# Attention value buffers: one persistent pair shared by the linear and softmax phases, unpadded to nine columns per head, with zeroed PSUM numerator banks

A Trainium2 kernel in raw Bass, reviewed for correctness before it was run.

## The reference

~~~python
import numpy as np
import jax
import jax.numpy as jnp
def _softmax(x, axis=-1):
    return jax.nn.softmax(x, axis=axis)
def _gelu(x):
    return jax.nn.gelu(x, approximate=True)
def _silu(x):
    return jax.nn.silu(x)
def _sigmoid(x):
    return jax.nn.sigmoid(x)
def _layernorm(x, axis=-1, eps=1e-05):
    m = jnp.mean(x, axis=axis, keepdims=True)
    v = jnp.var(x, axis=axis, keepdims=True)
    return (x - m) / jnp.sqrt(v + eps)
def _scatter_add(tgt, idx, src, axis=0):
    return tgt.at[idx].add(src)
def _segment_sum(src, seg, n):
    return jax.ops.segment_sum(src, seg, n)
kernel_name = 'mk_adaln_d1_jaxref_r8_2bd802'
def setup_inputs(seed: int=0):
    np.random.seed(seed)
    _w = jnp.asarray
    def _L0_attn_setup():
        import jax, jax.numpy as jnp
        import numpy as np
        NUM_HEADS = 16
        LN_EPS = 1e-05
        FEAT_EPS = 0.0001
        key = jax.random.key(seed)
        ks = jax.random.split(key, 4)
        B, L, D = (2, 256, 128)
        scale = 0.02
        return {'x': jax.random.normal(ks[0], (B, L, D), dtype=jnp.float32), 'Wqkv': jax.random.normal(ks[1], (3 * D, D), dtype=jnp.float32) * scale, 'bqkv': jnp.zeros((3 * D,), dtype=jnp.float32), 'Wout': jax.random.normal(ks[2], (D, D), dtype=jnp.float32) * scale, 'bout': jnp.zeros((D,), dtype=jnp.float32), 'gamma': jnp.ones((D,), dtype=jnp.float32), 'beta': jnp.zeros((D,), dtype=jnp.float32)}
    _L0_attn_in = _L0_attn_setup()
    def _L0_ffn_setup():
        import jax, jax.numpy as jnp
        import numpy as np
        B, N, D, H, E = (4, 128, 128, 16, 8)
        DK = D // H
        HID = 4 * D
        EPS = 1e-05
        def _layernorm(x, w, b):
            m = jnp.mean(x, axis=-1, keepdims=True)
            v = jnp.mean(jnp.square(x - m), axis=-1, keepdims=True)
            return (x - m) * jax.lax.rsqrt(v + EPS) * w + b
        def _msa(x, w_qkv, w_proj):
            b, n, d = x.shape
            qkv = (x @ w_qkv).reshape(b, n, 3, H, DK)
            q = qkv[:, :, 0].transpose(0, 2, 1, 3)
            k = qkv[:, :, 1].transpose(0, 2, 1, 3)
            v = qkv[:, :, 2].transpose(0, 2, 1, 3)
            attn = jnp.einsum('bhnd,bhmd->bhnm', q, k) * (1.0 / np.sqrt(DK))
            attn = jax.nn.softmax(attn, axis=-1)
            y = jnp.einsum('bhnm,bhmd->bhnd', attn, v)
            y = y.transpose(0, 2, 1, 3).reshape(b, n, d)
            return y @ w_proj
        def _moe_mlp(x, gate_w, gate_b, w1, w2):
            b, n, d = x.shape
            xf = x.reshape(b * n, d)
            logits = xf @ gate_w + gate_b
            one_hot = jax.nn.one_hot(jnp.argmax(logits, axis=-1), E, dtype=xf.dtype)
            h = jax.nn.gelu(jnp.einsum('td,edh->teh', xf, w1), approximate=True)
            y = jnp.einsum('teh,ehd->ted', h, w2)
            out = jnp.einsum('te,ted->td', one_hot, y)
            return out.reshape(b, n, d)
        key = jax.random.key(seed)
        ks = jax.random.split(key, 8)
        s = 0.02
        return {'x': jax.random.normal(ks[0], (B, N, D), jnp.float32), 'ln1_w': jnp.ones((D,), jnp.float32), 'ln1_b': jnp.zeros((D,), jnp.float32), 'w_qkv': jax.random.normal(ks[1], (D, 3 * D), jnp.float32) * s, 'w_proj': jax.random.normal(ks[2], (D, D), jnp.float32) * s, 'ln2_w': jnp.ones((D,), jnp.float32), 'ln2_b': jnp.zeros((D,), jnp.float32), 'gate_w': jax.random.normal(ks[3], (D, E), jnp.float32) * s, 'gate_b': jnp.zeros((E,), jnp.float32), 'w1': jax.random.normal(ks[4], (E, D, HID), jnp.float32) * s, 'w2': jax.random.normal(ks[5], (E, HID, D), jnp.float32) * s}
    _L0_ffn_in = _L0_ffn_setup()
    _L0_c = _w((lambda *s: np.random.randn(*s).astype(np.float32) * 0.05)(8, 128))
    _L0_wmod = _w((lambda *s: np.random.randn(*s).astype(np.float32) * 0.05)(128, 6 * 128) * 128 ** (-0.5))
    _d = {'L0_attn_x': _L0_attn_in['x'], 'L0_attn_Wqkv': _L0_attn_in['Wqkv'], 'L0_attn_bqkv': _L0_attn_in['bqkv'], 'L0_attn_Wout': _L0_attn_in['Wout'], 'L0_attn_bout': _L0_attn_in['bout'], 'L0_attn_gamma': _L0_attn_in['gamma'], 'L0_attn_beta': _L0_attn_in['beta'], 'L0_ffn_ln1_w': _L0_ffn_in['ln1_w'], 'L0_ffn_ln1_b': _L0_ffn_in['ln1_b'], 'L0_ffn_w_qkv': _L0_ffn_in['w_qkv'], 'L0_ffn_w_proj': _L0_ffn_in['w_proj'], 'L0_ffn_ln2_w': _L0_ffn_in['ln2_w'], 'L0_ffn_ln2_b': _L0_ffn_in['ln2_b'], 'L0_ffn_gate_w': _L0_ffn_in['gate_w'], 'L0_ffn_gate_b': _L0_ffn_in['gate_b'], 'L0_ffn_w1': _L0_ffn_in['w1'], 'L0_ffn_w2': _L0_ffn_in['w2'], 'L0_c': _L0_c, 'L0_wmod': _L0_wmod}
    _x0 = _d['L0_attn_x']
    _d['L0_attn_x'] = jax.random.normal(jax.random.fold_in(jax.random.key(seed), 1), (8, 512, 128), dtype=_x0.dtype)
    del _x0
    return _d
def reference(L0_attn_x, L0_attn_Wqkv, L0_attn_bqkv, L0_attn_Wout, L0_attn_bout, L0_attn_gamma, L0_attn_beta, L0_ffn_ln1_w, L0_ffn_ln1_b, L0_ffn_w_qkv, L0_ffn_w_proj, L0_ffn_ln2_w, L0_ffn_ln2_b, L0_ffn_gate_w, L0_ffn_gate_b, L0_ffn_w1, L0_ffn_w2, L0_c, L0_wmod):
    def _L0_attn_ref(x, Wqkv, bqkv, Wout, bout, gamma, beta):
        import jax, jax.numpy as jnp
        import numpy as np
        NUM_HEADS = 16
        LN_EPS = 1e-05
        FEAT_EPS = 0.0001
        B, L, D = x.shape
        H = NUM_HEADS
        E = D // H
        qkv = x @ Wqkv.T + bqkv
        q, k, v = jnp.split(qkv, 3, axis=-1)
        q = q.reshape(B, L, H, E)
        k = k.reshape(B, L, H, E)
        v = v.reshape(B, L, H, E)
        q = (jax.nn.elu(q) + 1.0 + FEAT_EPS) / jnp.sqrt(jnp.asarray(E, q.dtype))
        k = jax.nn.elu(k) + 1.0 + FEAT_EPS
        kv = jnp.einsum('blhe,blhf->blhef', k, v)
        kv_cumsum = jnp.cumsum(kv, axis=1)
        k_cumsum = jnp.cumsum(k, axis=1)
        num = jnp.einsum('blhe,blhef->blhf', q, kv_cumsum)
        den = jnp.einsum('blhe,blhe->blh', q, k_cumsum)[..., None] + FEAT_EPS
        out = (num / den).reshape(B, L, D)
        out = out @ Wout.T + bout
        mu = jnp.mean(out, axis=-1, keepdims=True)
        var = jnp.var(out, axis=-1, keepdims=True)
        return (out - mu) / jnp.sqrt(var + LN_EPS) * gamma + beta
    def _L0_ffn_ref(x, ln1_w, ln1_b, w_qkv, w_proj, ln2_w, ln2_b, gate_w, gate_b, w1, w2):
        import jax, jax.numpy as jnp
        import numpy as np
        B, N, D, H, E = (4, 128, 128, 16, 8)
        DK = D // H
        HID = 4 * D
        EPS = 1e-05
        def _layernorm(x, w, b):
            m = jnp.mean(x, axis=-1, keepdims=True)
            v = jnp.mean(jnp.square(x - m), axis=-1, keepdims=True)
            return (x - m) * jax.lax.rsqrt(v + EPS) * w + b
        def _msa(x, w_qkv, w_proj):
            b, n, d = x.shape
            qkv = (x @ w_qkv).reshape(b, n, 3, H, DK)
            q = qkv[:, :, 0].transpose(0, 2, 1, 3)
            k = qkv[:, :, 1].transpose(0, 2, 1, 3)
            v = qkv[:, :, 2].transpose(0, 2, 1, 3)
            attn = jnp.einsum('bhnd,bhmd->bhnm', q, k) * (1.0 / np.sqrt(DK))
            attn = jax.nn.softmax(attn, axis=-1)
            y = jnp.einsum('bhnm,bhmd->bhnd', attn, v)
            y = y.transpose(0, 2, 1, 3).reshape(b, n, d)
            return y @ w_proj
        def _moe_mlp(x, gate_w, gate_b, w1, w2):
            b, n, d = x.shape
            xf = x.reshape(b * n, d)
            logits = xf @ gate_w + gate_b
            one_hot = jax.nn.one_hot(jnp.argmax(logits, axis=-1), E, dtype=xf.dtype)
            h = jax.nn.gelu(jnp.einsum('td,edh->teh', xf, w1), approximate=True)
            y = jnp.einsum('teh,ehd->ted', h, w2)
            out = jnp.einsum('te,ted->td', one_hot, y)
            return out.reshape(b, n, d)
        x = x + _msa(_layernorm(x, ln1_w, ln1_b), w_qkv, w_proj)
        x = x + _moe_mlp(_layernorm(x, ln2_w, ln2_b), gate_w, gate_b, w1, w2)
        return x
    x = L0_attn_x
    mod = (_silu(L0_c) @ L0_wmod).reshape(L0_c.shape[0], 6, 1, -1)
    sa, ca, ga, sb, cb, gb = (mod[:, 0], mod[:, 1], mod[:, 2], mod[:, 3], mod[:, 4], mod[:, 5])
    ga = (2 * (ga >= 0) - 1) * jnp.maximum(jnp.abs(ga), 0.25)
    gb = (2 * (gb >= 0) - 1) * jnp.maximum(jnp.abs(gb), 0.25)
    h = _layernorm(x, axis=-1) * (1 + ca) + sa
    x = x + ga * _L0_attn_ref(h, L0_attn_Wqkv, L0_attn_bqkv, L0_attn_Wout, L0_attn_bout, L0_attn_gamma, L0_attn_beta)
    h = _layernorm(x, axis=-1) * (1 + cb) + sb
    x = x + gb * _L0_ffn_ref(h, L0_ffn_ln1_w, L0_ffn_ln1_b, L0_ffn_w_qkv, L0_ffn_w_proj, L0_ffn_ln2_w, L0_ffn_ln2_b, L0_ffn_gate_w, L0_ffn_gate_b, L0_ffn_w1, L0_ffn_w2)
    return x
_drawn_inputs = setup_inputs
def setup_inputs(seed=0):
    import zlib
    import numpy as np
    out = dict(_drawn_inputs(seed))
    spreads = {'L0_attn_bqkv': (0.0, 0.1),
     'L0_attn_bout': (0.0, 0.1),
     'L0_attn_gamma': (1.0, 0.2),
     'L0_attn_beta': (0.0, 0.375),
     'L0_ffn_ln1_w': (1.0, 0.6),
     'L0_ffn_ln1_b': (0.0, 0.8),
     'L0_ffn_ln2_w': (1.0, 0.6),
     'L0_ffn_ln2_b': (0.0, 0.8),
     'L0_ffn_gate_b': (0.0, 0.691)}
    factors = {'L0_attn_Wqkv': 4.199,
     'L0_ffn_w_qkv': 8.0,
     'L0_ffn_w_proj': 8.0,
     'L0_ffn_gate_w': 4.675,
     'L0_ffn_w1': 4.294,
     'L0_ffn_w2': 4.208}
    for name, (base, spread) in spreads.items():
        noise = np.random.default_rng([zlib.crc32(name.encode()), seed]).standard_normal(out[name].shape)
        drawn = base * np.exp(spread * noise) if base else spread * noise
        out[name] = jnp.asarray(drawn.astype(out[name].dtype))
    for name, factor in factors.items():
        out[name] = (out[name] * factor).astype(out[name].dtype)
    return out
~~~

## The kernel before

This version passed the check below.

Parts that the change does not touch are left out, as marked.

~~~python
import concourse.bass as bass
from concourse import mybir
from contextlib import ExitStack
F32 = mybir.dt.float32
BF16 = mybir.dt.bfloat16
I32 = mybir.dt.int32
U32 = mybir.dt.uint32
ALU = mybir.AluOpType
ACT = mybir.ActivationFunctionType
AX = mybir.AxisListType.X
P = 128
B = 8
L = 512
D = 128
H = 16
E = D // H
C = L // P
T = B * C
NE = 8
HID = 4 * D
HC = HID // P
MT = T + NE - 1
G = 4
GH = H // G
VW = 32
S = H // 2
KR = 6 * E
LN_EPS = 1e-5
FEAT_EPS = 1e-4
NM = 6
Q_PART = (0, 0, 0, 1, 1, 2)
K_PART = (0, 1, 2, 0, 1, 0)
LIN_HALF = [(p // GH) % 2 for p in range(H)]
LIN_SLOT = [GH * (p // (2 * GH)) + p % GH for p in range(H)]
SOFT_HALF = [(p % GH) // 2 for p in range(H)]
SOFT_SLOT = [2 * (p // GH) + p % 2 for p in range(H)]
C_ID, C_CAUSAL, C_HMASK, C_BEFORE, C_ONES = 0, P, 2 * P, 2 * P + H, 3 * P + H
C_TILES = 4 * P + H
C_J = C_TILES + T
C_FIRST = C_J + MT
C_ALL = C_FIRST + NE
class Buffers:
    pass
def adaln_kernel(nc, x, wqkv, bqkv, wout, bout, gamma, beta, ln1_w, ln1_b, w_qkv, w_proj,
                 ln2_w, ln2_b, gate_w, gate_b, w1, w2, c_in, wmod, consts, out):
    k = Buffers()
    (k.x, k.wqkv, k.bqkv, k.wout, k.bout, k.gamma, k.beta,
     k.ln1_w, k.ln1_b, k.w_qkv, k.w_proj, k.ln2_w, k.ln2_b,
     k.gate_w, k.gate_b, k.w1, k.w2, k.c_in, k.wmod, k.consts, k.out) = (
        x, wqkv, bqkv, wout, bout, gamma, beta, ln1_w, ln1_b, w_qkv, w_proj, ln2_w, ln2_b,
        gate_w, gate_b, w1, w2, c_in, wmod, consts, out)
    top = ExitStack()
    with top:
        def sb(name, shape, dt=F32, ctx=top):
            return ctx.enter_context(nc.sbuf_tensor(name, shape, dt))
        k.bank = [top.enter_context(nc.psum_tensor(f"bank{i}", [P, 4 * P], F32)) for i in range(4)]
        k.pair = [top.enter_context(nc.psum_tensor(f"pair{i}", [P, 8 * P], F32)) for i in range(2)]
        k.bank += [k.pair[0][:, 0:512], k.pair[0][:, 512:1024], k.pair[1][:, 0:512], k.pair[1][:, 512:1024]]
        k.x_all = sb("x_all", [P, T * D])
        k.v_all = sb("v_all", [P, T * D])
        k.fq_all = sb("fq_all", [P, B * L])
        k.h_all = sb("h_all", [P, T * D])
        k.qs = [sb(f"q_stack{i}", [P, S, L], BF16) for i in range(2)]
        k.ks = [sb(f"k_stack{i}", [P, 2, S, L], BF16) for i in range(2)]
        k.s_stk = [top.enter_context(nc.semaphore(f"stacks{i}")) for i in range(2)]
        k.mod4 = sb("mod4", [P, 4 * B * D])
        k.gb_all = sb("gb_all", [P, B * D])
        k.G_OF, k.B_OF, k.CB_OF, k.SB_OF = 0, B * D, 2 * B * D, 3 * B * D
        k.cst = sb("cst", [P, C_ALL])
        k.ident = k.cst[:, C_ID:C_ID + P]
        k.causal = k.cst[:, C_CAUSAL:C_CAUSAL + P]
        k.hmask = k.cst[:, C_HMASK:C_HMASK + H]
        k.wlt = sb("wlt", [P, 3 * D])
        k.woutt = sb("woutt", [P, D])
        k.wsm = sb("wsm", [P, 3 * D])
        k.wproj = sb("wproj", [P, D])
        k.gatew = sb("gatew", [P, NE])
        k.bq2 = sb("bq2", [P, 4])
        k.lnw = sb("lnw", [P, 2])
        k.ca1t = sb("ca1t", [P, B])
        k.sat = sb("sat", [P, B])
        k.rows = sb("rows", [P, 4 * D])
        k.BV, k.BO, k.L2W, k.L2B = (k.rows[:, i * D:(i + 1) * D] for i in range(4))
        k.gateb = sb("gateb", [P, NE])
# ... lines 85 to 90 left out
        k.parts_dram = nc.dram_tensor("bf16_parts", [B, 6, P, L], BF16).ap()
        k.xs_dram = nc.dram_tensor("experts_in", [MT * P, D], F32).ap()
        k.ys_dram = nc.dram_tensor("experts_out", [MT * P, D], F32).ap()
# ... lines 94 to 100 left out
def setup_phase(nc, k):
    with ExitStack() as ctx:
        def sb(name, shape, dt=F32):
            return ctx.enter_context(nc.sbuf_tensor(name, shape, dt))
        def sem(name):
            return ctx.enter_context(nc.semaphore(name))
# ... lines 107 to 152 left out
        for z in range(2):
            for half in range(2):
# ... lines 155 to 157 left out
                loads.append((k.bq2[64 * half:64 * half + 64, z:z + 1], bias_of[half]))
        for p in range(0, H, GH):
            vrows = k.wqkv[2 * D:3 * D, :].rearrange("(j h e) d -> h j e d", h=2, e=E)
            loads.append((wl_raw[E * p:E * (p + GH), 2, :], vrows[LIN_HALF[p], LIN_SLOT[p]:LIN_SLOT[p] + GH]))
            for half in range(2):
                prow = k.w_proj.rearrange("(j h e) d -> h j e d", h=2, e=E)
                q = p + 2 * half
                loads.append((k.wproj[E * q:E * (q + 2), :], prow[half, SOFT_SLOT[q]:SOFT_SLOT[q] + 2]))
        NL = len(loads)
        with nc.Block() as block:
            @block.sync
            def _(sp):
                with nc.allow_non_contiguous_dma("columns of biases"):
                    for dst, src in loads:
                        sp.dma_start(dst, src).then_inc(s_w, 16)
                xv = k.x.rearrange("b (c p) d -> p (b c) d", p=P)
                for i in range(4):
                    sp.dma_start(k.tiles(k.x_all[:], T)[:, i * C * 2:(i + 1) * C * 2, :],
                                 xv[:, i * C * 2:(i + 1) * C * 2, :]).then_inc(s_x, 16)
                sp.wait_ge(s_z, 1)
                sp.dma_start(k.xs_dram.rearrange("(j p) d -> p j d", p=P), k.rep(zero[:], MT)).then_inc(s_zd, 16)
                sp.wait_ge(s_x, 64)
                sp.wait_ge(s_zd, 16)
            @block.gpsimd
            def _(pool):
                pool.memset(zero[:], 0.0).then_inc(s_z, 1)
                pool.memset(k.halfneg[:], -0.5)
                for u in range(2):
                    pool.memset(k.qs[u][:], 0.0).then_inc(s_z, 1)
                pool.wait_ge(s_v, 2)
                pool.wait_ge(s_z, 3)
                pool.memset(k.ks[1][32:64, 0], 1.0)
                pool.memset(k.ks[1][96:128, 1], 1.0)
            @block.scalar
            def _(act):
                act.wait_ge(s_w, 16 * NL)
                act.activation(c_exp[:], c_raw[:], ACT.Exp, scale=-1.0).then_inc(s_e, 1)
                for b in range(B):
                    act.wait_ge(s_m, b + 2)
                    act.activation(mraw[:, b, :], k.bank[b % 2][:], ACT.Copy).then_inc(s_me, 1)
            @block.tensor
            def _(pe):
                pe.wait_ge(s_w, 16 * NL)
                for z in range(3):
                    pe.transpose(k.bank[0][:, z * P:(z + 1) * P], wl_raw[:, z, :], k.ident).then_inc(s_t, 1)
                pe.wait_ge(s_v, 11)
                pe.transpose(k.bank[0][:, 3 * P:4 * P], wo_pos[:], k.ident).then_inc(s_t, 1)
                pe.transpose(k.bank[1][:, 0:B], c_silu[:], k.ident[0:B, 0:B]).then_inc(s_t, 1)
                pe.wait_ge(s_v, 17)
# ... lines 207 to 300 left out
STACK_LOADS = [(side, half, i) for i in range(3) for side in range(2) for half in range(2)]
N_STACK = len(STACK_LOADS) * 16
# ... lines 303 to 319 left out
def linear_prepare(nc, k):
    N = U4 * C
    with ExitStack() as ctx:
        def sb(name, shape, dt=F32):
            return ctx.enter_context(nc.sbuf_tensor(name, shape, dt))
        def sem(name):
            return ctx.enter_context(nc.semaphore(name))
# ... lines 327 to 343 left out
        with nc.Block() as block:
# ... lines 345 to 358 left out
            def _(dve):
                with dve.Fori(0, B // U4) as it:
# ... lines 361 to 403 left out
                    features(3)
            @block.gpsimd
            def _(pool):
                pool.sem_inc(s_p3, 2)
# ... lines 408 to 474 left out
                                             k.wlt[:, 2 * D:3 * D], start=True, stop=True)
                        last.then_inc(s_v, 1)
                    qk(2)
                    qk(3)
                    for u in range(U4):
                        pe.wait_ge(s_vc, it * U4 + u + 1)
                        pe.wait_ge(s_ph, it * 2 * U4 + 2 * u + 2)
                        for c in range(C):
                            last = pe.transpose(k.bank[u][:, c * P:(c + 1) * P], fk[:, u, c * P:(c + 1) * P], k.ident)
                        last.then_inc(s_kt, 1)
                    pe.wait_ge(s_kc, it * U4 + U4)
def linear_attend(nc, k):
    with ExitStack() as ctx:
        def sb(name, shape, dt=F32):
            return ctx.enter_context(nc.sbuf_tensor(name, shape, dt))
        def sem(name):
            return ctx.enter_context(nc.semaphore(name))
        qs, ks = k.qs, k.ks
        kt = [sb(f"b_kt{i}", [P, C * D]) for i in range(2)]
        vp = [sb(f"b_vp{i}", [P, C, H, VW]) for i in range(2)]
        am = sb("b_am", [P, 2, GH, P])
        spad = [sb(f"b_spad{i}", [P, C - 1, H * VW]) for i in range(2)]
        nt = sb("b_nt", [P, 2, G * P])
        den = sb("b_den", [P, 2, H])
        on = sb("b_on", [P, 2, D])
        ot = sb("b_ot", [P, 2, D])
        s_init, s_vp = sem("b_init"), sem("b_values")
        s_ktl = [sem(f"b_k_loaded{i}") for i in range(2)]
        s_at, s_am, s_sm, s_sp = sem("b_products"), sem("b_masked"), sem("b_state"), sem("b_state_masked")
        s_nm, s_nt, s_tr, s_de = sem("b_numerators"), sem("b_numerators_out"), sem("b_turned"), sem("b_denominators")
        s_rc, s_on, s_oT, s_oc = sem("b_reciprocals"), sem("b_normalised"), sem("b_output_turned"), sem("b_output_copied")
        s_y, s_yc = sem("b_projected"), sem("b_projected_out")
        b_at = [k.bank[0], k.bank[1]]
        b_nm = [k.bank[2], k.bank[3]]
        b_state, b_tr, b_ot, b_y = k.bank[4], k.bank[5], k.bank[6], k.bank[7]
        NU = C * G
        STATE_AT = (7, 10, 13)
        EPS = FEAT_EPS * E ** 0.5
        with nc.Block() as block:
            @block.gpsimd
            def _(pool):
                for u in range(2):
                    pool.memset(vp[u][:], 0.0).then_inc(s_init, 1)
                for u in range(2):
                    pool.memset(spad[u][:], 0.0).then_inc(s_init, 1)
                wait(pool, s_init, 4)
                for u in range(2):
                    pool.memset(vp[u][:, :, :, E:E + 1], 1.0).then_inc(s_init, 1)
            @block.sync
            def _(sp):
                for u in range(2):
                    sp.dma_start(kt[u][:], k.h_all[:, u * C * D:(u + 1) * C * D]).then_inc(s_ktl[u], 16)
                with sp.Fori(1, B // 2) as it:
                    for u in range(2):
                        sp.wait_ge(s_nm, it * (2 * NU) + (u - 1) * NU)
                        sp.dma_start(kt[u][:], k.h_all[:, bass.ds(it * (2 * C * D) + u * C * D, C * D)]).then_inc(s_ktl[u], 16)
                        for load in STACK_LOADS:
                            load_stack(sp, k, u, it * 2 + u, *load)
            @block.tensor
            def _(pe):
                def state(it, b, u, c):
                    if c == 0:
                        wait(pe, s_ktl[u], it * 16 + 16)
                        wait(pe, s_vp, b + 1)
                    wait(pe, s_sp, b * (C - 1) + c)
                    pe.matmul(b_state[:, 0:H * (E + 1)], kt[u][:, c * D:(c + 1) * D],
                              vp[u][:, c, :, 0:E + 1], start=(c == 0), stop=(c == C - 2),
                              skip_group_check=True).then_inc(s_sm, 1)
                def products(it, b, u, n):
                    c, g = n // G, n % G
                    if n == 0:
                        wait(pe, k.s_stk[u], it * N_STACK + N_STACK)
                    wait(pe, s_am, b * NU + n - 1)
                    for j in range(GH):
                        half, slot = LIN_HALF[GH * g + j], LIN_SLOT[GH * g + j]
                        last = pe.matmul(b_at[n % 2][:, j * P:(j + 1) * P],
                                         ks[u][:, half, slot, c * P:(c + 1) * P],
                                         qs[u][:, slot, c * P:(c + 1) * P],
                                         start=True, stop=True)
                    last.then_inc(s_at, 1)
                def numerators(b, u, n):
                    c, g = n // G, n % G
                    cols = slice(g * P, (g + 1) * P)
                    if g == 0:
                        wait(pe, s_nt, b * C + c - 1)
                    if c:
                        if g == 0:
                            wait(pe, s_sp, b * (C - 1) + c)
                        pe.matmul(b_nm[c % 2][:, cols], spad[u][:, c - 1, cols],
                                  k.fq_all[:, bass.ds(b * L + c * P, P)], start=True, stop=False,
                                  skip_group_check=True)
                    wait(pe, s_am, b * NU + n + 1)
                    for j in range(GH):
                        last = pe.matmul(b_nm[c % 2][VW * j:VW * (j + 1), cols], vp[u][:, c, GH * g + j, :],
                                         am[:, n % 2, j, :], start=(c == 0), stop=True,
                                         tile_position=(0, VW * j), skip_group_check=True)
                    last.then_inc(s_nm, 1)
                def turn(q, c):
                    wait(pe, s_nt, q + 1)
                    wait(pe, s_on, q)
                    for g in range(G):
                        last = pe.transpose(b_tr[:, g * P:(g + 1) * P], nt[:, c % 2, g * P:(g + 1) * P], k.ident)
                    last.then_inc(s_tr, 1)
                def turn_back(q, c):
                    wait(pe, s_on, q + 1)
                    wait(pe, s_oc, q)
                    pe.transpose(b_ot[:, 0:P], on[:, c % 2, :], k.ident).then_inc(s_oT, 1)
                def project(b, q, c):
                    wait(pe, s_oc, q + 1)
                    if c == 0:
                        wait(pe, s_yc, b)
                    pe.matmul(b_y[:, c * P:(c + 1) * P], ot[:, c % 2, :], k.woutt[:],
                              start=True, stop=True).then_inc(s_y, 1)
                def body(it, first, last):
                    for u in range(2):
                        b = it * 2 + u
                        first_b, last_b = first and u == 0, last and u == 1
                        for n in range(NU):
                            c, g = n // G, n % G
                            q = b * C + c
                            if n + 1 < NU:
                                products(it, b, u, n + 1)
                            elif not last_b:
                                products(it + u, b + 1, 1 - u, 0)
                            numerators(b, u, n)
                            if g == 0 and not (first_b and c < 2):
                                project(b, q - 2, (c - 2) % C)
                            if g == 1 and not (first_b and c == 0):
                                turn(q - 1, (c - 1) % C)
                            if g == 3 and not (first_b and c == 0):
                                turn_back(q - 1, (c - 1) % C)
                            if n in STATE_AT and not last_b:
                                state(it + u, b + 1, 1 - u, STATE_AT.index(n))
                wait(pe, s_init, 6)
                for c in range(C - 1):
                    state(0, 0, 0, c)
                products(0, 0, 0, 0)
                paired(pe, body)
                q = B * C - 1
                turn(q, C - 1)
                project(B - 1, q - 1, C - 2)
                turn_back(q, C - 1)
                project(B - 1, q, C - 1)
            @block.vector
            def _(dve):
                def masked(b, n):
                    wait(dve, s_at, b * NU + n + 1)
                    wait(dve, s_nm, b * NU + n - 1)
                    dve.tensor_tensor(am[:, n % 2, :, :], k.tiles(b_at[n % 2][:], GH), k.rep(k.causal, GH),
                                      ALU.mult).then_inc(s_am, 1)
                def state(b, u, c):
                    wait(dve, s_sm, b * (C - 1) + c + 1)
                    dve.tensor_tensor(spad[u][:, c, :].rearrange("p (h w) -> p h w", h=H)[:, :, 0:E + 1],
                                      b_state[:, 0:H * (E + 1)].rearrange("p (h w) -> p h w", h=H),
                                      k.hmask.unsqueeze(2).to_broadcast([P, H, E + 1]),
# ... lines 630 to 638 left out
                                      den[:, c % 2, :].unsqueeze(2).to_broadcast([P, H, E]),
                                      ALU.mult).then_inc(s_on, 1)
                def output(b):
                    wait(dve, s_y, b * C + C)
                    dve.tensor_tensor(k.tiles(k.v_all[:, bass.ds(b * (C * D), C * D)], C), k.tiles(b_y[:], C),
                                      k.rep(k.BO, C), ALU.add).then_inc(s_yc, 1)
                def body(it, first, last):
                    for u in range(2):
                        b = it * 2 + u
                        first_b, last_b = first and u == 0, last and u == 1
                        for n in range(NU):
                            c, g = n // G, n % G
                            masked(b, n)
                            if g == 2 and not (first_b and c == 0):
                                normalise(b * C + c - 1, (c - 1) % C)
                            if n == 5 and not first_b:
                                output(b - 1)
                            if n - 1 in STATE_AT and not last_b:
                                state(b + 1, 1 - u, STATE_AT.index(n - 1))
                wait(dve, s_init, 6)
                for c in range(C - 1):
                    state(0, 0, c)
                paired(dve, body)
                normalise(B * C - 1, C - 1)
                output(B - 1)
            @block.scalar
            def _(act):
                def values(b, u):
                    wait(act, s_nm, (b - 1) * NU)
                    act.activation(vp[u][:, :, :, 0:E], k.v_all[:, bass.ds(b * (C * D), C * D)]
                                   .rearrange("p (c h e) -> p c h e", c=C, h=H), ACT.Copy).then_inc(s_vp, 1)
                def numerators_out(q, c):
                    wait(act, s_nm, (q + 1) * G)
                    wait(act, s_tr, q - 1)
                    act.activation(nt[:, c % 2, :], b_nm[c % 2][:], ACT.Copy).then_inc(s_nt, 1)
                def output_out(q, c):
                    wait(act, s_oT, q + 1)
                    act.activation(ot[:, c % 2, :], b_ot[:, 0:P], ACT.Copy).then_inc(s_oc, 1)
                def body(it, first, last):
                    for u in range(2):
                        b = it * 2 + u
                        for c in range(C):
                            q = b * C + c
                            if c == 0 and not (last and u == 1):
                                values(b + 1, 1 - u)
                            numerators_out(q, c)
                            if not (first and u == 0 and c == 0):
                                output_out(q - 1, (c - 1) % C)
                wait(act, s_init, 6)
                values(0, 0)
                paired(act, body)
                output_out(B * C - 1, C - 1)
def softmax_prepare(nc, k):
    N = U4 * C
    with ExitStack() as ctx:
        def sb(name, shape, dt=F32):
            return ctx.enter_context(nc.sbuf_tensor(name, shape, dt))
        def sem(name):
            return ctx.enter_context(nc.semaphore(name))
        st = sb("c_st", [P, N, 6])
        mv = sb("c_mv", [P, 3, N, 2])
        ve = sb("c_ve", [P, N])
        rs = sb("c_rs", [P, 3, N])
        xn = sb("c_xn", [P, N * D])
        tmp = sb("c_tmp", [P, N * D])
        ht = sb("c_ht", [P, U4 * L])
        r1 = sb("c_r1", [P, 2, L])
        parts = sb("c_parts", [P, U4 * 6 * L], BF16)
# ... lines 707 to 712 left out
        with nc.Block() as block:
# ... lines 714 to 729 left out
            def _(dve):
                with dve.Fori(0, B // U4) as it:
# ... lines 732 to 754 left out
                    for u in range(U4):
                        for z in range(2):
# ... lines 757 to 759 left out
                            dve.tensor_tensor(r1[:, z, :], k.bank[4 + 2 * (u % 2) + z][:],
                                              part(parts, u, z, 0),
                                              ALU.subtract).then_inc(s_r1, 1)
            @block.gpsimd
            def _(pool):
                pool.sem_inc(s_p3, 2)
# ... lines 766 to 812 left out
                        last.then_inc(s_tr, 1)
                    for u in range(U4):
                        pe.wait_ge(s_ht, it * U4 + u + 1)
                        if u >= 2:
                            pe.wait_ge(s_r1, it * 2 * U4 + 2 * (u - 1))
                        for z in range(2):
                            pe.matmul(k.bank[4 + 2 * (u % 2) + z][:], k.wsm[:, z * D:(z + 1) * D],
                                      ht[:, u * L:(u + 1) * L], start=True, stop=True).then_inc(s_pj, 1)
                        for c in range(C):
                            last = pe.matmul(k.bank[u][:, c * P:(c + 1) * P], ht[:, u * L + c * P:u * L + (c + 1) * P],
                                             k.wsm[:, 2 * D:3 * D], start=True, stop=True)
                        last.then_inc(s_v, 1)
def softmax_attend(nc, k):
    with ExitStack() as ctx:
        def sb(name, shape, dt=F32):
            return ctx.enter_context(nc.sbuf_tensor(name, shape, dt))
        def sem(name):
            return ctx.enter_context(nc.semaphore(name))
        qs, ks = k.qs, k.ks
        vp = [sb(f"d_vp{i}", [P, C, H, VW]) for i in range(2)]
        mx = sb("d_mx", [P, 2, 4 * C])
        mt = sb("d_mt", [4 * C, 2, P], BF16)
        den = sb("d_den", [P, 2, H])
        on = sb("d_on", [P, 2, D])
        ot = sb("d_ot", [P, 2, D])
        nt = k.fq_all[:].rearrange("p (u g q) -> p u g q", u=2, g=G)
        pt = k.mod4[:].rearrange("p (r x f) -> p r x f", r=2, x=2)
        s_init, s_vp = sem("d_init"), sem("d_values")
        s_m, s_mr, s_mt, s_mc = sem("d_max_scores"), sem("d_maxima"), sem("d_maxima_turned"), sem("d_maxima_copied")
        s_row = [sem(f"d_maxima_rows{i}") for i in range(2)]
        s_zero = [sem(f"d_rows_cleared{i}") for i in range(2)]
        s_s, s_e, s_pv, s_ne = sem("d_scores"), sem("d_probs"), sem("d_values_summed"), sem("d_numerators_out")
        s_ft, s_fr, s_fo = sem("d_turned"), sem("d_reciprocals"), sem("d_normalised")
        s_fb, s_fe, s_fp, s_fh = sem("d_turned_back"), sem("d_output_copied"), sem("d_projected"), sem("d_y_ready")
        b_m, b_num, b_misc, b_s = [k.bank[0], k.bank[1]], k.bank[2], k.bank[3], k.pair
        NG = 2 * G
        SCALE = E ** -0.5
        with nc.Block() as block:
            @block.sync
            def _(sp):
# ... lines 853 to 857 left out
                        sp.dma_start(qs[u][r:r + 1, 2 * g:2 * g + 2, :], mt[8 * half:8 * half + 8, i % 2, :]).then_inc(s_row[i % 2], 16)
                def body(it, first, last):
                    for i in range(NG):
                        n = it * NG + i
                        u, g = i // G, i % G
                        if g < 2 and not (last and u == 1):
                            if g == 0:
                                wait(sp, s_pv, n * C)
                                for half in range(2):
                                    r = 64 * half + KR
                                    sp.dma_start(qs[1 - u][r:r + 1, :, :], qs[1 - u][r + 1:r + 2, :, :]).then_inc(s_zero[1 - u], 16)
                            for load in STACK_LOADS[6 * g:6 * g + 6]:
                                load_stack(sp, k, 1 - u, it * 2 + u + 1, *load)
                        if not (last and i == NG - 1):
                            rows(i + 1, n + 1)
                rows(0, 0)
                paired(sp, body)
            @block.gpsimd
            def _(pool):
                for u in range(2):
                    pool.memset(vp[u][:], 0.0).then_inc(s_init, 1)
                wait(pool, s_init, 2)
                for u in range(2):
                    pool.memset(vp[u][:, :, :, E:E + 1], 1.0).then_inc(s_init, 1)
                def body(it, first, last):
                    for u in range(2):
                        b = it * 2 + u
                        wait(pool, s_pv, (b - 1) * (G * C))
                        for c in range(C):
                            pool.tensor_copy(vp[u][:, c, :, 0:E],
                                             k.v_all[:, bass.ds(b * (C * D) + c * D, D)].rearrange("p (h e) -> p h e", h=H)
                                             ).then_inc(s_vp, 1)
                paired(pool, body)
            @block.tensor
            def _(pe):
                def max_scores(i, n, x):
                    u, g = (i // G) % 2, i % G
                    if g == 0 and x == 0:
                        wait(pe, k.s_stk[u], (n - i) * (N_STACK // NG) + (i // NG + 1 + B // 2) * N_STACK)
                        wait(pe, s_zero[u], (n - i) * (32 // NG) + (i // NG + u) * 32)
                    qt, jj, half = x // 4, x // 2 % 2, x % 2
                    slot = 2 * g + jj
                    wait(pe, s_mr, n * 16 + x - 1)
# ... lines 901 to 905 left out
                    pe.transpose(b_misc[0:4 * C, 0:P], mx[:, i % 2, :], k.ident).then_inc(s_mt, 1)
                def scores(i, n, kt, x):
                    u, g = i // G, i % G
                    if kt == 0 and x == 0:
                        wait(pe, s_row[i % 2], (n - i % 2) * 16 + 32)
                    wait(pe, s_e, n * 8 + 2 * kt + x - 1)
                    for half in range(2):
                        slot = 2 * g + x
                        last = pe.matmul(b_s[x][:, half * L:(half + 1) * L], ks[u][:, half, slot, kt * P:(kt + 1) * P],
                                         qs[u][:, slot, :], start=True, stop=True)
                    last.then_inc(s_s, 1)
                def values(i, n, kt):
                    u, g = (i // G) % 2, i % G
                    wait(pe, s_e, n * 8 + 2 * kt + 2)
                    if kt == 0:
                        wait(pe, s_ne, n)
                        if g == 0:
                            wait(pe, s_vp, n * 1 + C)
                    for q in range(GH):
                        last = pe.matmul(b_num[VW * q:VW * (q + 1), :], vp[u][:, kt, GH * g + q, :],
                                         pt[:, kt % 2, q % 2, (q // 2) * L:(q // 2 + 1) * L],
                                         start=(kt == 0), stop=(kt == C - 1), tile_position=(0, VW * q),
                                         skip_group_check=True)
                    last.then_inc(s_pv, 1)
                def finish(i, n, step, turns):
                    u, c = (i // G + 1) % 2, i % G
                    f = n - G
                    if step == 0:
                        wait(pe, s_ne, n - c)
                        wait(pe, s_fh, f)
                        if turns:
                            wait(pe, s_mc, n + 2)
                        for g in range(G):
                            last = pe.transpose(b_misc[:, g * P:(g + 1) * P], nt[:, u, g, c * P:(c + 1) * P], k.ident)
                        last.then_inc(s_ft, 1)
                    elif step == 1:
                        wait(pe, s_fo, f + 1)
                        pe.transpose(b_misc[:, 0:P], on[:, c % 2, :], k.ident).then_inc(s_fb, 1)
                    else:
                        wait(pe, s_fe, f + 1)
                        pe.matmul(b_misc[:, 0:P], ot[:, c % 2, :], k.wproj[:], start=True, stop=True).then_inc(s_fp, 1)
                def body(it, first, last):
                    for i in range(NG):
                        n = it * NG + i
                        ahead = not (last and i + 2 >= NG)
                        behind = not (first and i < G)
                        for kt in range(C):
                            for x in range(2):
                                if ahead:
                                    max_scores(i + 2, n + 2, 4 * kt + x)
                                scores(i, n, kt, x)
                            if ahead:
                                max_scores(i + 2, n + 2, 4 * kt + 2)
                            if kt:
                                values(i, n, kt - 1)
                            elif not (first and i == 0):
                                values(i - 1, n - 1, C - 1)
                            if ahead:
                                max_scores(i + 2, n + 2, 4 * kt + 3)
                            if kt == 0 and not (last and i + 1 >= NG):
                                turn_maxima(i + 1, n + 1)
                            if kt and behind:
                                finish(i, n, kt - 1, not (last and i == NG - 1))
                wait(pe, s_init, 4)
                for n in range(2):
                    for x in range(16):
                        max_scores(n, n, x)
                turn_maxima(0, 0)
                paired(pe, body)
                values(NG - 1, B * G - 1, C - 1)
                for c in range(C):
                    for step in range(3):
                        finish(c, B * G + c, step, False)
            @block.vector
            def _(dve):
                def maximum(i, n, x):
                    qt, jj, half = x // 4, x // 2 % 2, x % 2
                    col = half * 8 + jj * 4 + qt
                    wait(dve, s_m, n * 16 + x + 1)
                    dve.reduce_max(mx[:, i % 2, col:col + 1], b_m[x % 2][:], AX).then_inc(s_mr, 1)
                def normalise(i, n):
                    c, f = i % G, n - G
                    heads = b_misc[:].rearrange("p (h w) -> p h w", h=H)
# ... lines 989 to 995 left out
                    wait(dve, s_fp, f + 1)
                    y = k.h_all[:, bass.ds(f * D, D)]
                    dve.tensor_tensor(y, y, b_misc[:, 0:P], ALU.add).then_inc(s_fh, 1)
                def body(it, first, last):
                    for i in range(NG):
                        n = it * NG + i
                        ahead = not (last and i + 2 >= NG)
                        behind = not (first and i < G)
                        for kt in range(C):
                            if ahead:
                                maximum(i + 2, n + 2, 4 * kt)
                                maximum(i + 2, n + 2, 4 * kt + 1)
                            if kt == 0 and not (first and i <= G):
                                add(i - 1, n - 1)
                            if kt == 2 and behind:
                                normalise(i, n)
                            if ahead:
                                maximum(i + 2, n + 2, 4 * kt + 2)
                                maximum(i + 2, n + 2, 4 * kt + 3)
                for n in range(2):
                    for x in range(16):
                        maximum(n, n, x)
                paired(dve, body)
                add(NG - 1, B * G - 1)
                for c in range(C):
                    normalise(c, B * G + c)
                    add(c, B * G + c)
            @block.scalar
            def _(act):
                def probs(i, n, kt, x):
                    wait(act, s_s, n * 8 + 2 * kt + x + 1)
                    if x == 0:
                        wait(act, s_pv, n * C + kt - 1)
                    act.activation(pt[:, kt % 2, x, :], b_s[x][:], ACT.Exp, scale=SCALE).then_inc(s_e, 1)
                def maxima_out(i, n):
                    wait(act, s_mt, n + 1)
                    wait(act, s_row[i % 2], (n - i % 2) * 16)
                    act.activation(mt[:, i % 2, :], b_misc[0:4 * C, 0:P], ACT.Copy, scale=-1.0).then_inc(s_mc, 1)
                def output_out(i, n):
                    wait(act, s_fb, n - G + 1)
                    act.activation(ot[:, i % 2, :], b_misc[:, 0:P], ACT.Copy).then_inc(s_fe, 1)
                def numerators_out(i, n):
                    wait(act, s_pv, n * C + C)
                    act.activation(nt[:, (i // G) % 2, i % G, :], b_num[:], ACT.Copy).then_inc(s_ne, 1)
                def body(it, first, last):
                    for i in range(NG):
# ... lines 1042 to 1056 left out
def route_phase(nc, k):
    with ExitStack() as ctx:
        def sb(name, shape, dt=F32):
            return ctx.enter_context(nc.sbuf_tensor(name, shape, dt))
# ... lines 1061 to 1069 left out
def gate(nc, k):
    N = U4 * C
    with ExitStack() as ctx:
        def sb(name, shape, dt=F32):
            return ctx.enter_context(nc.sbuf_tensor(name, shape, dt))
        def sem(name):
            return ctx.enter_context(nc.semaphore(name))
# ... lines 1077 to 1087 left out
        with nc.Block() as block:
# ... lines 1089 to 1096 left out
            def _(dve):
                with dve.Fori(0, B // U4) as it:
# ... lines 1099 to 1113 left out
                    dve.wait_ge(s_cp, it * U4 + U4)
            @block.gpsimd
            def _(pool):
                with pool.Fori(0, B // U4) as it:
# ... lines 1118 to 1143 left out
def sort_tokens(nc, k):
    with ExitStack() as ctx:
        def sb(name, shape, dt=F32):
            return ctx.enter_context(nc.sbuf_tensor(name, shape, dt))
        def sem(name):
            return ctx.enter_context(nc.semaphore(name))
# ... lines 1150 to 1164 left out
        FIRST = k.cst[:, C_FIRST:C_FIRST + NE]
        STARTS = k.cst[:, C_TILES:C_TILES + T]
        INDEX = k.cst[:, C_J:C_J + MT]
# ... lines 1168 to 1171 left out
        with nc.Block() as block:
# ... lines 1173 to 1232 left out
            def _(pe):
                pe.wait_ge(s_oh, 1)
                pe.matmul(k.bank[0][:, 0:T * NE], k.cst[:, C_BEFORE:C_BEFORE + P], flat(oh[:]), start=True, stop=True)
                pe.matmul(k.bank[1][:, 0:T * NE], k.cst[:, C_ONES:C_ONES + P], flat(oh[:]),
                          start=True, stop=True).then_inc(s_pr, 1)
            @block.gpsimd
            def _(pool):
                pool.wait_ge(s_slot, 1)
# ... lines 1241 to 1245 left out
def run_experts(nc, k):
    with ExitStack() as ctx:
        def sb(name, shape, dt=F32):
            return ctx.enter_context(nc.sbuf_tensor(name, shape, dt))
        def sem(name):
            return ctx.enter_context(nc.semaphore(name))
# ... lines 1252 to 1264 left out
        ITS = MT // R3
# ... lines 1266 to 1346 left out
def add_experts(nc, k):
    with ExitStack() as ctx:
        def sem(name):
            return ctx.enter_context(nc.semaphore(name))
        s_g = [sem(f"h_gathered{b}") for b in range(B)]
        s_y, s_m, s_o, s_out = sem("h_summed"), sem("h_gated"), sem("h_ready"), sem("h_stored")
        with nc.Block() as block:
            @block.gpsimd
            def _(pool):
                for t in range(T):
# ... lines 1357 to 1360 left out
            def _(dve):
                for b in range(B):
                    cols = slice(b * C * D, (b + 1) * C * D)
                    m = k.tiles(k.v_all[:, cols], C)
                    dve.wait_ge(s_g[b], 16 * C)
                    dve.tensor_tensor(m, m, k.tiles(k.h_all[:, cols], C), ALU.add).then_inc(s_y, 1)
                    dve.wait_ge(s_y, b + 1)
                    dve.tensor_tensor(m, m, k.rep(k.gb_all[:, b * D:(b + 1) * D], C), ALU.mult).then_inc(s_m, 1)
                    dve.wait_ge(s_m, b + 1)
                    dve.tensor_tensor(m, m, k.tiles(k.x_all[:, cols], C), ALU.add).then_inc(s_o, 1)
            @block.sync
            def _(sp):
# ... lines 1373 to 1377 left out
_INS = ['L0_attn_x', 'L0_attn_Wqkv', 'L0_attn_bqkv', 'L0_attn_Wout', 'L0_attn_bout', 'L0_attn_gamma', 'L0_attn_beta',
        'L0_ffn_ln1_w', 'L0_ffn_ln1_b', 'L0_ffn_w_qkv', 'L0_ffn_w_proj', 'L0_ffn_ln2_w', 'L0_ffn_ln2_b',
        'L0_ffn_gate_w', 'L0_ffn_gate_b', 'L0_ffn_w1', 'L0_ffn_w2', 'L0_c', 'L0_wmod']
def constants():
# ... lines 1382 to 1387 left out
    c[:, C_CAUSAL:C_CAUSAL + P] = p <= m
    slot_position = 2 * GH * (p % S // GH) + GH * (p // 64) + p % S % GH
    c[:, C_HMASK:C_HMASK + H] = slot_position == pos
    c[:, C_BEFORE:C_BEFORE + P] = p < m
# ... lines 1392 to 1396 left out
def kernel(**inputs):
# ... lines 1398 to 1403 left out
    for name, a in [(n, inputs[n]) for n in _INS] + [("consts", constants())]:
        a = _np.ascontiguousarray(a)
        arrays[f"in_{name}_dram"] = a
        args.append(nc.dram_tensor(f"in_{name}_dram", a.shape, _mybir.dt.from_np(a.dtype), kind="ExternalInput").ap())
    out = nc.dram_tensor("out_0_dram", (B, L, D), F32, kind="ExternalOutput").ap()
# ... lines 1409 to 1412 left out
~~~

## The change

Both attention phases kept a private pair of value buffers padded to 32 columns per head, and GpSimd cleared and re-seeded them at the start of each phase. The change keeps one pair, `k.vp`, of `E + 1` = 9 columns per head, filled with 1.0 once during setup, so that only the first `E` columns are rewritten and the ones column survives. The numerator matmuls then write 9 rows of each 32-row strip. VectorE clears the numerator banks, and the linear phase's `spad`, at the start of the attention phases so that the padding rows read back as zero.

~~~diff
--- before.py
+++ after.py
@@ -61,8 +61,9 @@
         k.fq_all = sb("fq_all", [P, B * L])
         k.h_all = sb("h_all", [P, T * D])
         k.qs = [sb(f"q_stack{i}", [P, S, L], BF16) for i in range(2)]
         k.ks = [sb(f"k_stack{i}", [P, 2, S, L], BF16) for i in range(2)]
+        k.vp = [sb(f"values{i}", [P, C, H, E + 1]) for i in range(2)]
         k.s_stk = [top.enter_context(nc.semaphore(f"stacks{i}")) for i in range(2)]
         k.mod4 = sb("mod4", [P, 4 * B * D])
         k.gb_all = sb("gb_all", [P, B * D])
         k.G_OF, k.B_OF, k.CB_OF, k.SB_OF = 0, B * D, 2 * B * D, 3 * B * D
@@ -183,8 +184,10 @@
                 pool.memset(zero[:], 0.0).then_inc(s_z, 1)
                 pool.memset(k.halfneg[:], -0.5)
                 for u in range(2):
                     pool.memset(k.qs[u][:], 0.0).then_inc(s_z, 1)
+                for u in range(2):
+                    pool.memset(k.vp[u][:], 1.0)
                 pool.wait_ge(s_v, 2)
                 pool.wait_ge(s_z, 3)
                 pool.memset(k.ks[1][32:64, 0], 1.0)
                 pool.memset(k.ks[1][96:128, 1], 1.0)
@@ -490,9 +493,9 @@
         def sem(name):
             return ctx.enter_context(nc.semaphore(name))
         qs, ks = k.qs, k.ks
         kt = [sb(f"b_kt{i}", [P, C * D]) for i in range(2)]
-        vp = [sb(f"b_vp{i}", [P, C, H, VW]) for i in range(2)]
+        vp = k.vp
         am = sb("b_am", [P, 2, GH, P])
         spad = [sb(f"b_spad{i}", [P, C - 1, H * VW]) for i in range(2)]
         nt = sb("b_nt", [P, 2, G * P])
         den = sb("b_den", [P, 2, H])
@@ -510,17 +513,8 @@
         NU = C * G
         STATE_AT = (7, 10, 13)
         EPS = FEAT_EPS * E ** 0.5
         with nc.Block() as block:
-            @block.gpsimd
-            def _(pool):
-                for u in range(2):
-                    pool.memset(vp[u][:], 0.0).then_inc(s_init, 1)
-                for u in range(2):
-                    pool.memset(spad[u][:], 0.0).then_inc(s_init, 1)
-                wait(pool, s_init, 4)
-                for u in range(2):
-                    pool.memset(vp[u][:, :, :, E:E + 1], 1.0).then_inc(s_init, 1)
             @block.sync
             def _(sp):
                 for u in range(2):
                     sp.dma_start(kt[u][:], k.h_all[:, u * C * D:(u + 1) * C * D]).then_inc(s_ktl[u], 16)
@@ -537,9 +531,9 @@
                         wait(pe, s_ktl[u], it * 16 + 16)
                         wait(pe, s_vp, b + 1)
                     wait(pe, s_sp, b * (C - 1) + c)
                     pe.matmul(b_state[:, 0:H * (E + 1)], kt[u][:, c * D:(c + 1) * D],
-                              vp[u][:, c, :, 0:E + 1], start=(c == 0), stop=(c == C - 2),
+                              vp[u][:, c], start=(c == 0), stop=(c == C - 2),
                               skip_group_check=True).then_inc(s_sm, 1)
                 def products(it, b, u, n):
                     c, g = n // G, n % G
                     if n == 0:
@@ -564,9 +558,9 @@
                                   k.fq_all[:, bass.ds(b * L + c * P, P)], start=True, stop=False,
                                   skip_group_check=True)
                     wait(pe, s_am, b * NU + n + 1)
                     for j in range(GH):
-                        last = pe.matmul(b_nm[c % 2][VW * j:VW * (j + 1), cols], vp[u][:, c, GH * g + j, :],
+                        last = pe.matmul(b_nm[c % 2][VW * j:VW * j + E + 1, cols], vp[u][:, c, GH * g + j, :],
                                          am[:, n % 2, j, :], start=(c == 0), stop=True,
                                          tile_position=(0, VW * j), skip_group_check=True)
                     last.then_inc(s_nm, 1)
                 def turn(q, c):
@@ -604,9 +598,9 @@
                             if g == 3 and not (first_b and c == 0):
                                 turn_back(q - 1, (c - 1) % C)
                             if n in STATE_AT and not last_b:
                                 state(it + u, b + 1, 1 - u, STATE_AT.index(n))
-                wait(pe, s_init, 6)
+                wait(pe, s_init, 4)
                 for c in range(C - 1):
                     state(0, 0, 0, c)
                 products(0, 0, 0, 0)
                 paired(pe, body)
@@ -654,9 +648,13 @@
                             if n == 5 and not first_b:
                                 output(b - 1)
                             if n - 1 in STATE_AT and not last_b:
                                 state(b + 1, 1 - u, STATE_AT.index(n - 1))
-                wait(dve, s_init, 6)
+                for bank in b_nm:
+                    dve.memset(bank[:], 0.0).then_inc(s_init, 1)
+                for u in range(2):
+                    dve.memset(spad[u][:], 0.0).then_inc(s_init, 1)
+                wait(dve, s_init, 4)
                 for c in range(C - 1):
                     state(0, 0, c)
                 paired(dve, body)
                 normalise(B * C - 1, C - 1)
@@ -683,9 +681,8 @@
                                 values(b + 1, 1 - u)
                             numerators_out(q, c)
                             if not (first and u == 0 and c == 0):
                                 output_out(q - 1, (c - 1) % C)
-                wait(act, s_init, 6)
                 values(0, 0)
                 paired(act, body)
                 output_out(B * C - 1, C - 1)
 def softmax_prepare(nc, k):
@@ -828,9 +825,9 @@
             return ctx.enter_context(nc.sbuf_tensor(name, shape, dt))
         def sem(name):
             return ctx.enter_context(nc.semaphore(name))
         qs, ks = k.qs, k.ks
-        vp = [sb(f"d_vp{i}", [P, C, H, VW]) for i in range(2)]
+        vp = k.vp
         mx = sb("d_mx", [P, 2, 4 * C])
         mt = sb("d_mt", [4 * C, 2, P], BF16)
         den = sb("d_den", [P, 2, H])
         on = sb("d_on", [P, 2, D])
@@ -873,13 +870,8 @@
                 rows(0, 0)
                 paired(sp, body)
             @block.gpsimd
             def _(pool):
-                for u in range(2):
-                    pool.memset(vp[u][:], 0.0).then_inc(s_init, 1)
-                wait(pool, s_init, 2)
-                for u in range(2):
-                    pool.memset(vp[u][:, :, :, E:E + 1], 1.0).then_inc(s_init, 1)
                 def body(it, first, last):
                     for u in range(2):
                         b = it * 2 + u
                         wait(pool, s_pv, (b - 1) * (G * C))
@@ -921,9 +913,9 @@
                         wait(pe, s_ne, n)
                         if g == 0:
                             wait(pe, s_vp, n * 1 + C)
                     for q in range(GH):
-                        last = pe.matmul(b_num[VW * q:VW * (q + 1), :], vp[u][:, kt, GH * g + q, :],
+                        last = pe.matmul(b_num[VW * q:VW * q + E + 1, :], vp[u][:, kt, GH * g + q, :],
                                          pt[:, kt % 2, q % 2, (q // 2) * L:(q // 2 + 1) * L],
                                          start=(kt == 0), stop=(kt == C - 1), tile_position=(0, VW * q),
                                          skip_group_check=True)
                     last.then_inc(s_pv, 1)
@@ -965,9 +957,9 @@
                             if kt == 0 and not (last and i + 1 >= NG):
                                 turn_maxima(i + 1, n + 1)
                             if kt and behind:
                                 finish(i, n, kt - 1, not (last and i == NG - 1))
-                wait(pe, s_init, 4)
+                wait(pe, s_init, 1)
                 for n in range(2):
                     for x in range(16):
                         max_scores(n, n, x)
                 turn_maxima(0, 0)
@@ -1011,8 +1003,9 @@
                                 normalise(i, n)
                             if ahead:
                                 maximum(i + 2, n + 2, 4 * kt + 2)
                                 maximum(i + 2, n + 2, 4 * kt + 3)
+                dve.memset(b_num[:], 0.0).then_inc(s_init, 1)
                 for n in range(2):
                     for x in range(16):
                         maximum(n, n, x)
                 paired(dve, body)
~~~

## The check

The check is the build for the chip, then a run in the instruction-level simulator with its race detector on. The run must end, and the outputs must be finite and agree with the reference within bounds. The ways it can end:

A. it passes
B. a data race: two accesses to the same memory (SBUF, PSUM or DRAM) that nothing orders, a PSUM bank conflict among them
C. a semaphore race: a wait that different increments can meet, or an increment or clear that is not ordered with a wait and can change what the wait sees
D. deadlock or hang: instructions wait on each other for ever, whether the build finds the cycle, the simulator stops, or the run times out
E. NaN or inf turns up in an output or on the way
F. wrong values: finite, but they differ from the reference by more than the check allows
G. a read of memory that was never written or still holds another tile's data, or an access out of bounds
H. the build refuses the kernel: no space, an operand or instruction that the hardware rules do not allow, or a check of the builder such as low-precision accumulation
I. the chip stops the program with an error

## The review, before the run

**Padding rows of the numerator banks (least trusted).** ScalarE still evacuates all 128 rows (`b_nm[c % 2][:]`, `b_num[:]`), but the value matmuls now write only rows `VW * j:VW * j + E + 1`.

- Linear, bank 2 (c = 0, 2): at the first c = 0, rows 9..31 of each strip hold the VectorE memset. At c = 2 the `spad` matmul writes all 128 rows. `spad` is zero beyond column 9 of each head, because `state` writes only `[:, :, 0:E + 1]`. The next batch's c = 0 therefore finds zeros again.
- Linear, bank 3 (c = 1, 3): every use starts with the full-height `spad` matmul.
- Softmax, bank 2: nothing but the memset touches rows 9..31, so they stay zero.

No NaN or stale row reaches the transposes.

**Written bits.** By the Trainium skill's PSUM page, `start=True` clears bits and not data, so the memset zeros survive. For c > 0 the `spad` matmul sets the bits under the nine accumulating rows. In softmax, kt = 0 sets the bits under the rows that kt = 1..3 add to.

**Groups.** For c > 0, `stop=True` now covers 9 of the 32 rows that the `spad` matmul opened. Those matmuls carry `skip_group_check=True`. The passing version already reads `b_state` between matmuls with `stop=False` under that flag. A tracker that still recorded the open rows could object in `softmax_prepare`, which uses banks 2 and 3 without the flag; this looks unlikely.

**`s_init`, linear.** VectorE increments it 2 + 2 = 4 times. PE and VectorE each wait for 4. GpSimd's six increments are gone, and ScalarE's wait on them is gone too. ScalarE needs none: `values(0, 0)` writes only `k.vp`, seeded in an earlier Block. Its bank read is ordered memset → `s_init` → PE → `s_nm`.

**`s_init`, softmax.** There is one increment, and PE waits for 1 before any matmul. ScalarE's `b_num` read follows through `s_pv`. GpSimd writes columns `0:E` with no wait for the first two batches. The earlier readers of `k.vp` were in `linear_attend`, with `softmax_prepare` between.

**Setup memset.** `pool.memset(k.vp[u][:], 1.0)` has no increment. Neither do the `k.halfneg` and `k.ks[1]` memsets beside it, which already rely on the end of the Block. `s_z` still reaches 3.

**Reuse inside a phase.** `values(b + 1, 1 - u)` waits `s_nm` ≥ b·16, so batch b−1 is finished with that buffer. GpSimd waits `s_pv` ≥ (b−1)·16, so batch b−2 is finished. PE's softmax wait n + C with n = 4b equals 4(b+1) copies. These are unchanged. Nobody writes column E after setup.

**VectorE on itself.** `spad` memset, then `state` writes: `wait(dve, s_init, 4)` separates them.

**Shapes.** `vp[u][:, c]` is [P, 16, 9] against 144 output columns, as before. The stationary operand [128, 9] gives 9 rows at partitions 0, 32, 64 and 96, matching `tile_position`. Fewer than 32 output rows already occur in `turn_maxima` (16), though without an explicit tile position. ScalarE's strided output keeps a uniform head step (144 = 16·9).

**Space.** The visible persistent buffers total about 143.9 KB per partition, and `k.vp` adds 2·2304 = 4608 B. `softmax_prepare`'s visible tensors take about 54.3 KB, giving about 203 KB of the roughly 213 KB usable. `linear_attend` shrinks. `linear_prepare` is partly hidden; it would fail only if it had used nearly all the room before.

**Blocks without GpSimd.** `linear_attend` no longer has a GpSimd program. `add_experts` shows no tensor or scalar program, so leaving an engine out appears accepted.

**Numerics.** The useful products are the same; only multiplications by padding zeros disappear.

Chances: A 86%, B 3%, C 1%, D 1%, E 1%, F 1%, G 1%, H 5%, I 1%.

Forecast: A.

## The result

The version failed with a data race.

~~~text
RaceCondition: Serialization hazard (Pool instruction with Q7 core 2 writing SBUF partitions 32-47 then Pool instruction with Q7 core 0 writing SBUF partitions 32-47): the earlier instruction is Pool instruction #10 and engine Pool is only synchronized with Pool instructions through #8 when the current instruction issues; two Q7 cores both reading, or both writing, the same 16 SBUF partitions at the same time can corrupt data and hang the Pool engine (seen on trn2 hardware). Make the Pool engine wait for the earlier instruction's completion before it issues the current one.
Earlier instruction:
I-102 :  PL Memset out=[dt.float32@values1_set:[[576, 128], [1, 576]]] mode=Const constant=1065353216 
Current instruction:
I-105 :  PL Memset wait:S[zero_ready]>=3 out=[dt.bfloat16@k_stack1_set+262144:[[8192, 32], [1, 4096]]] mode=Const constant=16256 
~~~

## The repair

A later version passed the same check. Against the failing version:

~~~diff
--- before.py
+++ after.py
@@ -180,21 +180,21 @@
                 sp.wait_ge(s_x, 64)
                 sp.wait_ge(s_zd, 16)
             @block.gpsimd
             def _(pool):
                 pool.memset(zero[:], 0.0).then_inc(s_z, 1)
                 pool.memset(k.halfneg[:], -0.5)
                 for u in range(2):
                     pool.memset(k.qs[u][:], 0.0).then_inc(s_z, 1)
                 for u in range(2):
-                    pool.memset(k.vp[u][:], 1.0)
+                    pool.memset(k.vp[u][:], 1.0).then_inc(s_z, 1)
                 pool.wait_ge(s_v, 2)
-                pool.wait_ge(s_z, 3)
+                pool.wait_ge(s_z, 5)
                 pool.memset(k.ks[1][32:64, 0], 1.0)
                 pool.memset(k.ks[1][96:128, 1], 1.0)
             @block.scalar
             def _(act):
                 act.wait_ge(s_w, 16 * NL)
                 act.activation(c_exp[:], c_raw[:], ACT.Exp, scale=-1.0).then_inc(s_e, 1)
                 for b in range(B):
                     act.wait_ge(s_m, b + 2)
                     act.activation(mraw[:, b, :], k.bank[b % 2][:], ACT.Copy).then_inc(s_me, 1)
~~~

## Why

**The fault.** The change puts two full-height memsets into the GpSimd program of `setup_phase`, and neither increments a semaphore:

`pool.memset(k.vp[u][:], 1.0)`

They stand between the counted memsets of `k.qs` and the two narrow memsets of `k.ks[1]`. The wait in front of the narrow memsets was left as `pool.wait_ge(s_z, 3)`.

**The two instructions.** The earlier one, I-102, writes `values1` with pattern `[[576, 128], [1, 576]]`. That is C·H·(E+1) = 4·16·9 = 576 elements on 128 partitions, the `u = 1` trip of the new loop. The later one, I-105, writes `k_stack1` at offset 262144 = 32·8192 over 32 partitions. That is `pool.memset(k.ks[1][32:64, 0], 1.0)`.

The two tensors share no byte. The message objects to the cores: in the 128-partition memset, core 2 writes partitions 32-47. In the 32-partition memset that starts at 32, core 0 writes them.

**The count.** Counted in code order from #10 for `values1`, and taking Pool numbers as consecutive, `values0` is #9, `qs[1]` #8, `qs[0]` #7, `halfneg` #6 and `zero` #5. The increments of `s_z` come from #5, #7 and #8. So `s_z` ≥ 3 proves completion through #8, which is the number in the message. Nothing says that #9 or #10 has finished when I-105 issues.

Before the change, #8 was the last memset in front of the wait, so a count of 3 covered every one of them.

The wait on `s_v` does not help. The checker credits only Pool instructions through #8 after it.

**The repair.** `.then_inc(s_z, 1)` on the `k.vp` memsets adds two increments, so `s_z` reaches 1 + 2 + 2 = 5. `pool.wait_ge(s_z, 5)` then holds both `k.ks[1]` memsets until `values1` has completed. The same wait covers the second one, on partitions 96 to 127.

Both lines are needed. With the old threshold of 3 the new increments would prove nothing more, and a threshold of 5 without them could not be reached from the increments visible. The visible `sp.wait_ge(s_z, 1)` is unaffected, because `zero` is still first.

This is a cure: the increment is attached to the memset itself and marks its completion. No line of the repair is unrelated.

**The rest of the change.** The nine-row matmuls, the zeroed banks and the moved `s_init` counts do not appear in the repair. The later version passed with them as they are.

**Not settled.** One increment on the last `k.vp` memset with a wait for 4 might be enough, since the uncounted `halfneg` lies within the range credited through #8; this is not run. The run stopped at the memset on partitions 32 to 63, so it does not show whether the one on 96 to 127 would have been reported too.

## On a chip

Possibly: the tool message says that two Q7 cores writing the same 16 partitions at once can corrupt data and hang the Pool engine, "seen on trn2 hardware". The Trainium skill's GPSIMD Engine Reference agrees that consecutive Pool instructions are no barrier between cores, but the case it describes is a stale read, so the write-against-write harm rests on the message alone. This program was not run on a chip.

## The review in hindsight

The review looked at the right line and passed it: "`pool.memset(k.vp[u][:], 1.0)` has no increment. Neither do the `k.halfneg` and `k.ks[1]` memsets beside it, which already rely on the end of the Block. `s_z` still reaches 3." It asked who reads the values later and whether the old count is still reached, not what that count covers. It took for granted that instructions on one engine, writing different tensors, need no order among themselves.

The likeness to the neighbours does not hold. `k.halfneg` is issued before the counted `k.qs` memsets, so the count of 3 covers it. The `k.ks[1]` memsets come after the wait. Only the new memsets lie between the last counted instruction and the wait.

The code held a clue. `pool.wait_ge(s_z, 3)` stands before a write to `k.ks[1]`, yet the three counted memsets write `zero` and `k.qs`, which share no bytes with it. A wait without a data dependency should have prompted the question of what it protects. The full-height memsets followed by one on `32:64` point to an answer, given that Q7 cores are not ordered against each other. That core 0 serves partitions 32-47 in the narrow memset was not readable from the code, and the GPSIMD Engine Reference gives those partitions to core 2; the message shows it.

The bank, written-bit and `s_init` findings were not contradicted by the check: the repaired version passed with those lines unchanged.

## What to carry to other kernels

When an instruction is added to a GpSimd program, check it against the Pool instructions around it, even if they write different tensors. Where the start partition changes and the two ranges overlap, say from 128 partitions to a slice that starts at 32, different Q7 cores can write the same 16 partitions, so the later instruction needs a wait for the earlier one's completion or an explicit drain. An instruction put between the last counted one and a wait is not covered by that wait as it stands; here its own increment and a raised threshold covered it. A wait that protects no shared bytes deserves an explanation before anything is put in front of it.
